# A change to a kernel

A Trainium2 kernel in raw Bass. Each change is traced through the code before it is run; then its result is given, and at the end why.

## The inputs

The reference program's inputs, by name, type and shape:

~~~text
x: float32 [3125, 256]
src: int32 [50000]
dst: int32 [50000]
edge_type_16: int32 [50000]
edge_weight1: float32 [50000, 1]
L0_gnn_w1: float32 [16, 128, 2, 2]
L0_gnn_loop_w1: float32 [256, 256]
L0_gnn_b1: float32 [256]
L0_gnn_w2: float32 [16, 128, 2, 2]
L0_gnn_loop_w2: float32 [256, 256]
L0_gnn_b2: float32 [256]
L0_ffn_Wr: float32 [256, 8]
L0_ffn_br: float32 [8]
L0_ffn_W1: float32 [8, 256, 256]
L0_ffn_b1: float32 [8, 256]
L0_ffn_g1: float32 [8, 256]
L0_ffn_be1: float32 [8, 256]
L0_ffn_m1: float32 [8, 256]
L0_ffn_v1: float32 [8, 256]
L0_ffn_W2: float32 [8, 256, 256]
L0_ffn_b2: float32 [8, 256]
L0_ffn_g2: float32 [8, 256]
L0_ffn_be2: float32 [8, 256]
L0_ffn_m2: float32 [8, 256]
L0_ffn_v2: float32 [8, 256]
L0_ffn_Wo: float32 [8, 256, 256]
L0_ffn_bo: float32 [8, 256]
L1_gnn_W1: float32 [256, 256]
L1_gnn_b1: float32 [256]
L1_gnn_W2: float32 [256, 256]
L1_gnn_att_src: float32 [256]
L1_gnn_att_dst: float32 [256]
L1_gnn_b2: float32 [256]
L1_ffn_Wr: float32 [256, 8]
L1_ffn_br: float32 [8]
L1_ffn_W1: float32 [8, 256, 512]
L1_ffn_b1: float32 [8, 512]
L1_ffn_W2: float32 [8, 512, 256]
L1_ffn_b2: float32 [8, 256]
L1_ffn_gamma: float32 [256]
L1_ffn_beta: float32 [256]
L2_gnn_W_self: float32 [256, 256]
L2_gnn_W_neigh: float32 [256, 256]
L2_ffn_Wg: float32 [256, 8]
L2_ffn_bg: float32 [8]
L2_ffn_W1: float32 [8, 256, 1024]
L2_ffn_b1: float32 [8, 1024]
L2_ffn_W2: float32 [8, 1024, 256]
L2_ffn_b2: float32 [8, 256]
L3_gnn_W1: float32 [256, 256]
L3_gnn_a1_src: float32 [4, 64]
L3_gnn_a1_dst: float32 [4, 64]
L3_gnn_b1: float32 [256]
L3_gnn_ln_g: float32 [256]
L3_gnn_ln_b: float32 [256]
L3_gnn_W2: float32 [256, 256]
L3_gnn_a2_src: float32 [1, 256]
L3_gnn_a2_dst: float32 [1, 256]
L3_gnn_b2: float32 [256]
L3_ffn_attention_mask: float32 [8, 1, 1, 256]
L3_ffn_wr: float32 [256, 1]
L3_ffn_br: float32 [1]
L3_ffn_w1: float32 [256, 1024]
L3_ffn_b1: float32 [1024]
L3_ffn_w2: float32 [1024, 256]
L3_ffn_b2: float32 [256]
~~~

## The kernel

This version passes the check below. Parts that the changes do not touch are left out, as marked.

~~~python
from contextlib import ExitStack
import numpy as np
import concourse.bass as bass
from concourse import mybir
ALU = mybir.AluOpType
ACT = mybir.ActivationFunctionType
AX = mybir.AxisListType.X
F32 = mybir.dt.float32
BF16 = mybir.dt.bfloat16
I32 = mybir.dt.int32
U32 = mybir.dt.uint32
F16 = mybir.dt.float16
U16 = mybir.dt.uint16
P = 128
# ... lines 15 to 17 left out
NPT = 125
NT = N // NPT
# ... lines 20 to 25 left out
KT = 440
NG = KT // G
RING = 5
UN = 5
GW = UN * NPT
# ... lines 31 to 35 left out
TB = 256
NB_X = 32
# ... lines 38 to 41 left out
        self.eng, self.sem, self.n = eng, sem, 0
# ... lines 43 to 55 left out
    for sem in sems:
# ... lines 57 to 61 left out
        self.eng, self.sem, self.i, self.per, self.n = eng, sem, i, per, 0
# ... lines 63 to 73 left out
class Phase:
    def __init__(self, nc, tag):
        self.nc, self.tag, self.ctx, self.sems = nc, tag, ExitStack(), []
# ... lines 77 to 85 left out
    def sb(self, name, shape, dt=F32):
        return self.ctx.enter_context(self.nc.sbuf_tensor(f"{self.tag}_{name}", shape, dt))
    def sem(self, name):
        self.sems.append(self.ctx.enter_context(self.nc.semaphore(f"{self.tag}_{name}")))
        return self.sems[-1]
    def by_rows(self, name, n):
        return [Net.ctx.enter_context(self.nc.semaphore(f"{self.tag}_{name}{h}")) for h in range(n)]
# ... lines 93 to 136 left out
def sort_edges(K, rec, addr):
    nc = K.nc
    with Phase(nc, "sort") as ph:
# ... lines 140 to 160 left out
        def _(sp):
# ... lines 162 to 169 left out
            slots = K.rec_dram[0:KT * P, :].rearrange("(p k) c -> p k c", p=P)
            sp.dma_start(slots, rec_sb[:, :, :]).then_inc(defaults, 16)
# ... lines 172 to 258 left out
def edge_rows(K):
    nc = K.nc
    with Phase(nc, "edge_rows") as ph:
# ... lines 262 to 282 left out
        def _(sp):
            slots = K.rec_dram[0:KT * P, :].rearrange("(p k) c -> p k c", p=P)
            sp.dma_start(rec_sb[:, :, :], slots).then_inc(loaded, 16)
# ... lines 286 to 288 left out
def relation_tables(K, tag, w_name, loop_name, pre, pre_steps, norm, scatter=None):
    nc = K.nc
    with Phase(nc, tag) as ph:
        loaded, prep, dchain = ph.sem("loaded"), ph.sem("prep"), ph.sem("dchain")
        s_pre, s_tr, s_xt, s_mm = ph.sem("pre"), ph.sem("tr"), ph.sem("xt"), ph.sem("mm")
# ... lines 294 to 299 left out
        bias = ph.sb("bias", [P, D])
# ... lines 301 to 312 left out
        def _(sp):
# ... lines 314 to 318 left out
            sp.dma_start(bias[:, :], K.inp["L0_gnn_b1"].partition_broadcast(P)).then_inc(loaded, 16)
# ... lines 320 to 334 left out
        def _(dve):
# ... lines 336 to 362 left out
            def rows(it, u):
# ... lines 364 to 366 left out
                pre(dve, turn, it * UN + u, u, xin[:, u, :], mv, bias).then_inc(s_pre, 1)
# ... lines 368 to 422 left out
        def _(pe):
# ... lines 424 to 433 left out
            with pe.Fori(0, NT // UN) as it:
                turn_rows(it, 0)
                for u in range(UN):
# ... lines 437 to 440 left out
                    for q in range(NQ - 1):
# ... lines 442 to 446 left out
                        pe.matmul(K.ps[:, banks[q % 4], :], xt[:, u, c, :],
                                  diag[:, c, rg * 4:rg * 4 + 4, :].rearrange("p r f -> p (r f)"),
                                  start=True, stop=True).then_inc(s_mm, 1)
                    for c in range(DC):
                        mm = pe.matmul(K.ps[:, 6, 0:D], xt[:, u, c, :], w_loop[:, c, :], start=c == 0, stop=c == DC - 1)
                    mm.then_inc(s_mm, 1)
def edge_sum_cells(K, tag, table, rows, weights, first, many):
# ... lines 454 to 457 left out
    with Phase(nc, tag) as ph:
        s_zeroed, s_hot, s_mm, s_free = (ph.sem(n) for n in ("zeroed", "hot", "mm", "free"))
        s_one, s_out, moved, stored = (ph.sem(n) for n in ("one", "out", "moved", "stored"))
# ... lines 461 to 479 left out
        def _(pool):
            pool.iota(columns_i, [[CW, CROWS], [1, CW]], base=0, channel_multiplier=0).then_inc(s_columned, 1)
            for g in range(NG):
                b = g % RING
                if g >= RING:
                    pool.wait_ge(s_mm, (g - RING + 1) * G + 1)
                for u in range(G):
                    k = g * G + u
                    pool.indirect_dma_start(rows_in[:, b, u, :], None, table,
                                            bass.IndirectOffsetOnAxis(rows[:, k:k + 1], 0)).then_inc(gathered[b], 16)
        @block.vector
        def _(dve):
# ... lines 492 to 500 left out
            for g in range(NG):
                b = g % RING
                if g >= RING:
                    dve.wait_ge(s_mm, (g - RING + 1) * G + 1)
# ... lines 505 to 513 left out
        def _(act):
# ... lines 515 to 521 left out
            for t in range(NT):
# ... lines 523 to 527 left out
                act.copy(K.acc[:, t, 0:D], sums(side)).then_inc(s_out, 1)
                for j in range(whole):
                    act.copy(stage[:, j * 4:j * 4 + 4, u, :], cells(side, j).rearrange("p (s n) -> p s n", n=NPT)).then_inc(s_out, 1)
                if rest:
                    act.copy(stage[:, whole * 4:many, u, :], others(side).rearrange("p (s n) -> p s n", n=NPT)).then_inc(s_out, 1)
                act.wait_ge(s_out, (t + 1) * outs)
# ... lines 534 to 539 left out
        def _(sp):
            for g in range(NT // UN):
                sp.wait_ge(s_out, (g + 1) * UN * outs)
# ... lines 543 to 546 left out
        def _(pe):
            pe.sem_inc(s_mm, 1)
            pe.sem_inc(s_free, 2)
            pe.wait_ge(s_zeroed, 2 * outs)
            for g in range(NG):
# ... lines 552 to 556 left out
                for q, tile in enumerate(tiles):
                    side = tile % 2
                    hold(pe, s_free, tile + 1)
                    for u in range(q * PAIR, q * PAIR + PAIR):
# ... lines 561 to 566 left out
                        pe.matmul(K.ps[:, bass.ds(side * 4 + 3, 1), 0:D].rearrange("p a n -> p (a n)"), hot[:, b, u, :], rows_in[:, b, u, :],
                                  start=False, stop=True, skip_group_check=True).then_inc(s_mm, 1)
def dense_sum(K, tag, rows, masks=False):
    nc = K.nc
    with Phase(nc, tag) as ph:
        s_wide, s_mm, s_out, s_bits, s_tr, s_flip = (ph.sem(n) for n in ("wide", "mm", "out", "bits", "tr", "flip"))
# ... lines 573 to 596 left out
        def _(act):
            act.sem_inc(s_mm, UN)
            with act.Fori(0, NT // UN) as g:
# ... lines 600 to 604 left out
                for u in range(UN):
                    hold(act, s_mm, (g + 1) * NT + UN)
                    act.copy(K.acc[0:NPT, g * UN + u, 0:D], K.ps[0:NPT, u, 0:D]).then_inc(s_out, 1)
# ... lines 608 to 638 left out
        def _(pe):
            pe.sem_inc(s_out, 1)
            pe.sem_inc(s_flip, 1)
            with pe.Fori(0, NT // UN) as g:
                for s in range(NT):
# ... lines 644 to 650 left out
                    mm.then_inc(s_mm, 1)
# ... lines 652 to 657 left out
def node_pass(K, tag, w_names, vectors, pre, norm=None, post=None, act_post=None, pool_post=None, keep_xt=False,
              keep_xn=False, gates=None, cols=0, scores=None, relu=False, early=None, ones_cols=None):
    nc = K.nc
    heads, src_name, dst_name = scores if scores is not None else (0, None, None)
# ... lines 662 to 665 left out
    with Phase(nc, tag) as ph:
        loaded, s_stats, s_aggr, s_var, s_rstd, s_inv = (ph.sem(n) for n in ("loaded", "stats", "aggr", "var", "rstd", "inv"))
        s_half, s_pre, s_tr, s_xt, s_mm = (ph.sem(n) for n in ("half", "pre", "tr", "xt", "mm"))
        s_post, s_apost, s_ppost, s_w, s_exp, s_sum = (ph.sem(n) for n in ("post", "apost", "ppost", "w", "exp", "sum"))
# ... lines 670 to 678 left out
        tools.logits, tools.marked, tools.top = (ph.sb(n, [P, NT, 8]) for n in ("logits", "marked", "top"))
# ... lines 680 to 714 left out
        def _(dve):
# ... lines 716 to 737 left out
            def weigh_vectors():
                dve.wait_ge(loaded, n_loads)
                f = D // heads
                for j, name in enumerate((src_name, dst_name)):
                    dve.tensor_tensor(prod[:, j, :, :], w_sb[:, :, 0:D], vec[name][:, :].unsqueeze(1).to_broadcast([P, DC, D]),
                                      ALU.mult).then_inc(s_w, 1)
                dve.wait_ge(s_w, 2)
                for j in range(2):
                    for c in range(DC):
                        dve.tensor_reduce(w_sb[:, c, D + j * heads:D + (j + 1) * heads],
                                          prod[:, j, c, :].rearrange("p (h f) -> p h f", h=heads), AX, ALU.add).then_inc(s_w, 1)
            def use(i):
                if gates is not None:
                    dve.wait_ge(s_mm, (i + 1) * UN)
# ... lines 752 to 775 left out
        def _(act):
# ... lines 777 to 782 left out
            for t in range(NT + LAG):
                if norm is not None and t % UN == 0 and 0 < t // UN < NT // UN - 1:
                    root(t // UN + 1)
                if t < NT:
                    act.wait_ge(s_tr, t + 1)
                    if products and not keep_xt and t >= XB:
                        act.wait_ge(s_mm, t - XB + 1)
                    source = ps_t(t).rearrange("p (c f) -> p c f", c=DC)
                    if relu:
                        act.activation(turned(t), source, ACT.Relu).then_inc(s_xt, 1)
                    else:
                        act.copy(turned(t), source).then_inc(s_xt, 1)
                if has_act and t >= LAG:
                    act.wait_ge(s_mm, t - LAG + 1)
# ... lines 797 to 810 left out
        def _(pe):
# ... lines 812 to 822 left out
            if scores is not None:
                pe.wait_ge(s_w, 2 + 2 * DC)
            for t in range(NT if products else 0):
# ... lines 826 to 833 left out
                mm.then_inc(s_mm, 1)
# ... lines 835 to 841 left out
class SoftmaxGates:
    exp = True
    def __init__(self, K, bias_name):
        self.K, self.bias_name = K, bias_name
# ... lines 846 to 851 left out
    def final(self, dve, link, ps, tools):
        logits, top = tools.logits[:, :, :], tools.top[:, :, 0]
        wide = [P, NT, 8]
        dve.tensor_tensor(logits, logits, top.unsqueeze(2).to_broadcast(wide), ALU.subtract).then_inc(tools.s_sum, 1)
# ... lines 856 to 859 left out
class TopTwoGates:
    exp = True
    def __init__(self, K, bias_name):
        self.K, self.bias_name = K, bias_name
    def batch(self, dve, link, i, ps, tools):
        tiles = range(i * UN, (i + 1) * UN)
        here = slice(i * UN, (i + 1) * UN)
# ... lines 867 to 873 left out
    def final(self, dve, link, ps, tools):
        logits, marked, top = tools.logits[:, :, :], tools.marked[:, :, :], tools.top[:, :, 0]
        wide = [P, NT, 8]
        dve.tensor_tensor(logits, logits, top.unsqueeze(2).to_broadcast(wide), ALU.subtract).then_inc(tools.s_sum, 1)
        dve.wait_ge(tools.s_exp, 1)
        link(dve.scalar_tensor_tensor(out=logits, in0=marked, scalar=-BIG, in1=logits, op0=ALU.is_equal, op1=ALU.mult))
# ... lines 880 to 885 left out
        self.K, self.bias_name = K, bias_name
# ... lines 887 to 891 left out
def dense_experts(K, tag):
# ... lines 893 to 896 left out
    with Phase(nc, tag) as ph:
        consts, prep, turned = ph.sem("consts"), ph.sem("prep"), ph.sem("turned")
        w_in = [ph.sem("w_in0"), ph.sem("w_in1")]
        s_one, s_h1, s_two, s_h2, s_out, s_add = (ph.sem(n) for n in ("one", "h1", "two", "h2", "out", "add"))
        s_bias, s_root = ph.sem("bias"), ph.sem("root")
# ... lines 902 to 911 left out
        B = {n: cst[:, i, :, :] for i, n in enumerate(order)}
# ... lines 913 to 917 left out
        def _(sp):
            for i, n in enumerate(order):
                rows = K.inp[f"L0_ffn_{n}"].rearrange("e (c p) -> (e c) p", p=P)
                dst = raw[i * ES:(i + 1) * ES, :] if i < 8 else raw2[(i - 8) * ES:(i - 7) * ES, :]
                sp.dma_start(dst, rows).then_inc(consts, 16)
            sp.dma_start(bo[:, :, :].rearrange("p e d -> p (e d)"),
                         K.inp["L0_ffn_bo"].rearrange("e d -> (e d)").partition_broadcast(P)).then_inc(consts, 16)
            with sp.Fori(0, NE // 2) as eo:
                for b in range(2):
                    ahead(sp, s_out, eo * (2 * NT) if b == 0 else eo * (2 * NT))
# ... lines 928 to 931 left out
        def _(dve):
# ... lines 933 to 947 left out
            with dve.Fori(0, NE) as e:
                with dve.Fori(0, NCH) as ch:
                    n = e * NT + ch * UN
                    for u in range(UN):
                        t = ch * UN + u
                        ahead(dve, s_out, n + u + 1)
# ... lines 954 to 957 left out
                        dve.scalar_tensor_tensor(out=K.x[:, t, :], in0=y[:, u % 2, :], scalar=K.gate[:, t, bass.ds(e, 1)],
                                                 in1=K.x[:, t, :], op0=ALU.mult, op1=ALU.add).then_inc(s_add, 1)
        @block.scalar
        def _(act):
# ... lines 962 to 966 left out
            with act.Fori(0, NE) as e:
                with act.Fori(0, NCH) as ch:
                    n = e * (NCH * 4) + ch * 4
                    for h in range(2):
                        for c in range(DC):
                            hold(act, s_one, n + h * 2 + c + 1)
                            ahead(act, s_two, n if h == 0 else n)
                            act.activation(h1[:, h, c, :], ps_one[h][c], ACT.Relu, bias=B["be1"][:, bass.ds(e, 1), c],
                                           scale=B["g1"][:, bass.ds(e, 1), c]).then_inc(s_h1, 1)
                    for h in range(2):
                        for c in range(DC):
                            ahead(act, s_two, n + h * 2 + c + 1)
                            ahead(act, s_out, e * NT + ch * UN)
                            act.activation(h2[:, c, h * HF:(h + 1) * HF], ps_two[h][c], ACT.Relu,
                                           bias=B["be2"][:, bass.ds(e, 1), c],
                                           scale=B["g2"][:, bass.ds(e, 1), c]).then_inc(s_h2, 1)
        @block.tensor
        def _(pe):
            start(pe, s_two, s_out)
# ... lines 986 to 989 left out
            with pe.Fori(0, NE // 2) as eo:
                for b in range(2):
                    hold(pe, w_in[b], (eo + 1) * 48)
                    with pe.Fori(0, NCH) as ch:
# ... lines 994 to 1012 left out
                        for u in range(UN):
# ... lines 1014 to 1019 left out
                            mm.then_inc(s_out, 1)
def heads_of(ap, heads):
    f = D // heads
    return ap[:, 0:heads * (f + 1)].rearrange("p (h f) -> p h f", h=heads)
def ones_of(K, heads):
    f = D // heads
    return K.acc[:, :, 0:heads * (f + 1)].rearrange("p t (h f) -> p t h f", h=heads)[:, :, :, f]
def attention_rows(K, heads):
    f = D // heads
    def act_post(act, t, ps, tools):
        return act.copy(heads_of(K.acc[:, t, :], heads)[:, :, 0:f], ps[:, 0:D].rearrange("p (h f) -> p h f", h=heads))
    return act_post
class AttentionInput:
    CELLS, MASKS = 3, 3
    def __init__(self, K, tag, scope):
        nc = K.nc
        self.K = K
        self.s_cell, self.s_mask = ([Net.ctx.enter_context(nc.semaphore(f"{tag}_{n}{b}")) for b in range(many)]
                                    for n, many in (("cell", self.CELLS), ("mask", self.MASKS)))
        self.cell = scope.enter_context(nc.sbuf_tensor(f"{tag}_cell", [P, self.CELLS, UN * GW + 1], U16))
        self.masks = scope.enter_context(nc.sbuf_tensor(f"{tag}_masks", [P, self.MASKS, N + 1], BF16))
# ... lines 1041 to 1043 left out
    def cell_in(self, sp, i):
        b, g, q = i % self.CELLS, i // UN % (NT // UN), i % UN
        sp.dma_start(self.cell[:, b, 0:UN * GW].rearrange("p (s n) -> p s n", n=GW),
# ... lines 1047 to 1052 left out
def dense_attention(K, tag, given, heads, loops, bias_name, relu=False, to_aux=False):
    nc = K.nc
    f, NG5 = D // heads, NT // UN
    NGR = heads * NG5
    NB, LOOKS = NGR * UN, heads * NT
    RB, CB3, MB = 4, given.CELLS, given.MASKS
    BAND = 4 * NPT
    W = f + 1
    across = W <= P
    MM, OUTS = (2, 2) if across else (UN, 2 * UN)
    def looks_by(b):
        return min(LOOKS, b + 8, 5 + 2 * (b + 1))
# ... lines 1065 to 1078 stand in the diff
        spare = K.aux[:, :, :].rearrange("p t d -> p (t d)")
        srow = [spare[:, h % 2 * N:(h % 2 + 1) * N] for h in range(heads)]
        sums = K.xt[:, :, :].rearrange("p c n -> p (c n)").rearrange("p (t d) -> p t d", d=D)
        block = ph.block()
        src, dst = [K.score_src[:, :, h] for h in range(heads)], [K.score_dst[:, :, h] for h in range(heads)]
        node_rows = [heads_of(K.acc[:, s, :], heads) for s in range(NT)]
        def five(a, g):
            return a[0:NPT, g * UN:(g + 1) * UN]
        def looped(b):
            g, q = b // UN % NG5, b % UN
            return q == g and g * UN < loops
        diags = [sum(looped(c) for c in range(b + 1)) for b in range(NB)]
        @block.sync
        def _(sp):
# ... lines 1093 to 1095 left out
            sp.dma_start(bias[:, :], K.inp[bias_name].partition_broadcast(P)).then_inc(s_bias, 16)
# ... lines 1097 to 1099 left out
            for b in range(CB3, NB + CB3):
                if b < NB:
                    sp.wait_ge(s_p, (b - CB3 + 1) * UN)
# ... lines 1103 to 1108 left out
        def _(dve):
            link = Chain(dve, step)
            def look(n):
# ... lines 1112 to 1115 left out
                dve.tensor_tensor_reduce(out=masks[0:NPT, n % MB, 0:N], in0=masks[0:NPT, n % MB, 0:N], in1=srow[h][0:NPT, :],
                                         scale=1.0, scalar=-BIG, op0=ALU.add, op1=ALU.max,
                                         accum_out=top[0:NPT, h, t:t + 1]).then_inc(s_max, 1)
            def shift(r):
                h, g = r // NG5, r % NG5
                t, m = five(top[:, h, :], g), five(low[:, h, :], g)
                dve.wait_ge(s_max, (r + 1) * UN)
                if g * UN < loops:
                    link(dve.tensor_tensor(t, t, five(src[h], g), ALU.max))
                link(dve.tensor_tensor(t, t, five(dst[h], g), ALU.add))
                link(dve.scalar_tensor_tensor(out=m, in0=t, scalar=0.2, in1=t, op0=ALU.mult, op1=ALU.max))
                if g * UN >= loops:
                    link(dve.scalar_tensor_tensor(out=m, in0=five(K.degree, g), scalar=0.0, in1=m, op0=ALU.is_gt, op1=ALU.mult))
                dve.scalar_tensor_tensor(out=m, in0=five(dst[h], g), scalar=0.2, in1=m, op0=ALU.mult,
# ... lines 1130 to 1144 stand in the diff
                        own = cell[0:NPT, b % CB3, u * (GW + NPT):u * (GW + NPT) + NPT]
                        ins = dve.tensor_tensor(own, own, K.ident[0:NPT, 0:NPT], ALU.add)
                    ins.then_inc(s_diag, 1)
            def weigh(b):
                parts = UN if b == 0 else 1
                dve.wait_ge(s_cell[b % CB3], (b // CB3 + 1) * 16)
                if looped(b):
                    dve.wait_ge(s_diag, diags[b])
                for i in range(parts):
                    n = UN // parts
                    dve.wait_ge(s_e, b * UN + (i + 1) * n)
                    here = ring[0:NPT, b % RB, i * n:(i + 1) * n, :].rearrange("p u n -> p (u n)")
                    dve.scalar_tensor_tensor(out=here, in0=here, scalar=1.0, in1=cell[0:NPT, b % CB3, i * n * GW:(i + 1) * n * GW],
                                             op0=ALU.min, op1=ALU.mult).then_inc(s_p, n)
            def finish(g):
                dve.wait_ge(s_out, ((heads - 1) * NG5 + g + 1) * OUTS)
# ... lines 1161 to 1164 left out
                link(dve.tensor_tensor(y.rearrange("p t (h f) -> p t h f", h=heads), y.rearrange("p t (h f) -> p t h f", h=heads),
                                       total[0:NPT, t, :].unsqueeze(3).to_broadcast([NPT, UN, heads, f]), ALU.mult))
                wide = bias[0:NPT, :].unsqueeze(1).to_broadcast([NPT, UN, D])
# ... lines 1168 to 1176 left out
            dve.tensor_scalar(dst8[0:NPT, :, 0:heads], K.score_dst[0:NPT, :, 0:heads], 0.8, None, ALU.mult).then_inc(s_parts, 1)
            dve.tensor_scalar(src8[0:NPT, :, 0:heads], K.score_src[0:NPT, :, 0:heads], 0.8, None, ALU.mult).then_inc(s_parts, 1)
            dve.tensor_scalar(src2[0:NPT, :, 0:heads], K.score_src[0:NPT, :, 0:heads], 0.2, None, ALU.mult).then_inc(s_parts, 1)
# ... lines 1180 to 1186 left out
            for b in range(NB):
                if b + 1 < NB:
# ... lines 1189 to 1196 left out
                if b % UN == 3 and b // UN > (heads - 1) * NG5:
                    dve.wait_ge(s_bias, 16)
                    finish(b // UN - (heads - 1) * NG5 - 1)
            finish(NG5 - 1)
        @block.scalar
        def _(act):
            def rows_out(r):
                act.wait_ge(s_wide, r + 1)
                if r >= 2:
                    act.wait_ge(s_w, (r - 1) * UN * UN)
                act.copy(rows[:, r % 2, :, 0:BAND], K.ps[:, 5:7, 0:BAND]).then_inc(s_rows, 1)
                act.copy(rows[:, r % 2, :, BAND:GW], K.ps[:, 7, 0:2 * NPT].rearrange("p (j n) -> p j n", j=2)).then_inc(s_rows, 1)
            def row_out(h, i, bank):
# ... lines 1210 to 1226 stand in the diff
                if across:
                    side = r % 2 * 2
                    if r > 0:
                        act.wait_ge(s_back, r)
                    act.copy(turned[0:W, 0:BAND], K.ps[0:W, side, 0:BAND]).then_inc(s_turned, 1)
                    act.wait_ge(s_mm, (r + 1) * NT * MM)
                    act.copy(turned[0:W, BAND:GW], K.ps[0:W, side + 1, 0:NPT]).then_inc(s_turned, 1)
                    return
                for u in range(UN):
                    act.wait_ge(s_mm, ((r + 1) * NT - 1) * UN + u + 1)
                    act.copy(sums[0:NPT, g * UN + u, h * f:(h + 1) * f], K.ps[0:NPT, u, 0:f]).then_inc(s_out, 1)
                    act.copy(total[0:NPT, g * UN + u, h:h + 1], K.ps[0:NPT, u, f:W]).then_inc(s_out, 1)
            def settle(r):
                h, g = r // NG5, r % NG5
                act.wait_ge(s_back, r + 1)
                back = K.ps[0:NPT, 4, 0:UN * W].rearrange("p (u w) -> p u w", w=W)
                act.copy(sums[0:NPT, g * UN:(g + 1) * UN, h * f:(h + 1) * f], back[:, :, 0:f]).then_inc(s_out, 1)
                act.copy(total[0:NPT, g * UN:(g + 1) * UN, h:h + 1], back[:, :, f:W]).then_inc(s_out, 1)
            act.activation(warm[:, :], K.ones[:, 0:1], ACT.Exp)
            for i in range(7):
# ... lines 1247 to 1259 stand in the diff
                    rows_out(r + 1)
# ... lines 1261 to 1268 stand in the diff
                    settle(r - 1)
            evict(NGR - 1)
            if across:
                settle(NGR - 1)
        @block.tensor
        def _(pe):
            def spread(r):
                h, g = r // NG5, r % NG5
                pe.wait_ge(s_top, r + 1)
                pe.wait_ge(s_rows, r * 2)
                for j, a in enumerate((dst8[:, :, h], low[:, h, :])):
                    for u in range(UN):
                        out = K.ps[:, 5 + j, u * NPT:(u + 1) * NPT] if u < 4 else K.ps[:, 7, j * NPT:(j + 1) * NPT]
                        mm = pe.matmul(out, a[0:NPT, g * UN + u:g * UN + u + 1].to_broadcast([NPT, P]), K.ident[0:NPT, 0:NPT],
                                       start=True, stop=True)
                mm.then_inc(s_wide, 1)
            def row(h, i, bank):
                for t in range(i * 4, min(i * 4 + 4, NT)):
                    mm = pe.matmul(K.ps[:, bank, t % 4 * NPT:(t % 4 + 1) * NPT], src[h][0:NPT, t:t + 1].to_broadcast([NPT, P]),
                                   K.ident[0:NPT, 0:NPT], start=True, stop=True)
                mm.then_inc(s_row, 1)
            def turn_back(r):
                pe.wait_ge(s_turned, (r + 1) * 2)
                if r > 0:
                    pe.wait_ge(s_out, r * OUTS)
# ... lines 1294 to 1299 left out
            pe.wait_ge(s_parts, 3)
            spread(0)
            for b in range(NB):
                r, q = b // UN, b % UN
                h, g = r // NG5, r % NG5
                for v in range(UN):
                    s = q * UN + v
                    pe.wait_ge(s_p, b * UN + (v + 1 if b == 0 else UN))
                    if across:
# ... lines 1309 to 1311 left out
                        pe.matmul(K.ps[0:W, side, 0:BAND], node_rows[s][0:NPT, h, :], ring[0:NPT, b % RB, v, 0:BAND],
                                  start=s == 0, stop=s == NT - 1).then_inc(s_mm, 1)
                        pe.matmul(K.ps[0:W, side + 1, 0:NPT], node_rows[s][0:NPT, h, :], ring[0:NPT, b % RB, v, BAND:GW],
                                  start=s == 0, stop=s == NT - 1).then_inc(s_mm, 1)
                        continue
                    for u in range(UN):
                        if s == 0 and r > 0:
                            pe.wait_ge(s_out, ((r - 1) * UN + u + 1) * 2)
                        pe.matmul(K.ps[0:NPT, u, 0:W], ring[0:NPT, b % RB, v, u * NPT:(u + 1) * NPT],
                                  node_rows[s][0:NPT, h, :], start=s == 0, stop=s == NT - 1).then_inc(s_mm, 1)
# ... lines 1322 to 1325 left out
                if q == 4 and g < 3 and h + 1 < heads:
                    pe.wait_ge(s_rows, (r + 2) * 2)
# ... lines 1328 to 1331 left out
def add_mean(K, tag):
    nc = K.nc
    with Phase(nc, tag) as ph:
# ... lines 1335 to 1338 left out
        def _(dve):
# ... lines 1340 to 1343 left out
            link(dve.tensor_tensor(sums, sums, weight[:, :].unsqueeze(2).to_broadcast([P, NT, D]), ALU.mult))
            dve.tensor_tensor(K.x[:, :, :], K.x[:, :, :], sums, ALU.add)
def degree_roots(K):
    nc = K.nc
    with Phase(K.nc, "dinv") as ph:
        a, b, loaded, s_wide, s_mm = (ph.sem(n) for n in ("a", "b", "loaded", "wide", "mm"))
        totals = ph.sb("totals", [NT, NT // UN, GW], U16)
        wide = ph.sb("wide", [NT, NT // UN, GW])
# ... lines 1352 to 1356 left out
        def _(pe):
# ... lines 1358 to 1361 left out
            mm.then_inc(s_mm, 1)
        @block.vector
        def _(dve):
            dve.wait_ge(loaded, 16)
            dve.tensor_copy(wide[:, :, :], totals[:, :, :]).then_inc(s_wide, 1)
            dve.wait_ge(s_mm, 1)
# ... lines 1368 to 1376 left out
def residual(K, tag, bias_name):
    nc = K.nc
    with Phase(nc, tag) as ph:
        loaded, step, cleared, x_loaded = ph.sem("loaded"), ph.sem("step"), ph.sem("cleared"), ph.sem("x_loaded")
        bias = ph.sb("bias", [P, D])
        block = ph.block()
        @block.sync
        def _(sp):
# ... lines 1385 to 1388 left out
            sp.dma_start(bias[:, :], K.inp[bias_name].partition_broadcast(P)).then_inc(loaded, 16)
        @block.vector
        def _(dve):
# ... lines 1392 to 1395 left out
            link(dve.tensor_tensor(K.aux[:, :, :], K.aux[:, :, :], bias[:, :].unsqueeze(1).to_broadcast([P, NT, D]), ALU.add))
            dve.wait_ge(x_loaded, 32)
            link(dve.tensor_tensor(K.x[:, :, :], K.x[:, :, :], K.aux[:, :, :], ALU.add))
def wide_experts(K, tag, turns, pairs, HC, act, load, target, beside=None):
# ... lines 1400 to 1403 left out
    with Phase(nc, tag) as ph:
        w_in = [ph.sem(f"w_in{b}") for b in range(pairs)]
        s_one, s_h, s_out, s_bias, s_add, s_index = (ph.sem(n) for n in ("one", "h", "out", "bias", "add", "index"))
# ... lines 1407 to 1423 left out
        def _(dve):
            start(dve, s_add, s_bias)
            with dve.Fori(0, turns) as eo:
                for b in range(pairs):
                    hold(dve, w_in[b], (eo + 1) * 64)
                    with dve.Fori(0, NCH) as ch:
                        n = (eo * pairs + b) * NT + ch * UN
                        if beside is not None:
                            turn = LoopChain(dve, bchain, ch, 2 * UN)
                            for u in range(UN):
                                beside(dve, turn, ch * UN + u)
                                ahead(dve, s_out, n + u + 1)
                                dve.tensor_tensor(target[:, ch * UN + u, :], ps_out[u % 2], b2[:, b, :], ALU.add).then_inc(s_bias, 1)
                            turn.end()
                        for u in range(UN if beside is None else 0):
                            t = ch * UN + u
                            ahead(dve, s_out, n + u + 1)
# ... lines 1441 to 1447 left out
        def _(sc):
            with sc.Fori(0, turns) as eo:
                for b in range(pairs):
                    hold(sc, w_in[b], (eo + 1) * 64)
                    with sc.Fori(0, NCH) as ch:
# ... lines 1453 to 1455 left out
                        for hc in range(HC):
                            for half in range(2):
                                hold(sc, s_one, n + hc * 2 + half + 1)
                                sc.activation(h[:, hc, half * HF:(half + 1) * HF], ps_one[(hc * 2 + half) % 4], act,
                                              bias=b1[:, b, hc:hc + 1]).then_inc(s_h, 1)
        @block.tensor
        def _(pe):
            start(pe, s_out)
            with pe.Fori(0, turns) as eo:
                for b in range(pairs):
                    hold(pe, w_in[b], (eo + 1) * 64)
                    with pe.Fori(0, NCH) as ch:
# ... lines 1468 to 1479 left out
                        for u in range(UN):
# ... lines 1481 to 1484 left out
                            mm.then_inc(s_out, 1)
def route_tokens(K, tag):
# ... lines 1487 to 1489 left out
    with Phase(nc, tag) as ph:
        step, counted, zeroed, scan = ph.sem("step"), ph.sem("counted"), ph.sem("zeroed"), ph.sem("scan")
        s_mask, s_slots, s_ring, filled, iota_done = (ph.sem(n) for n in ("mask", "slots", "ring", "filled", "iota_done"))
# ... lines 1493 to 1520 left out
        def _(dve):
# ... lines 1522 to 1525 left out
            dve.tensor_scalar(flat(mask), flat(K.gate), 0.0, real[:, 0:1], ALU.is_gt, ALU.mult).then_inc(s_mask, 1)
# ... lines 1527 to 1571 left out
        def _(pool):
            pool.iota(num_i[:, :], [[1, NB_X]], base=0, channel_multiplier=0).then_inc(iota_done, 1)
# ... lines 1574 to 1588 left out
def sorted_experts(K, tag, load, act, HC):
    nc = K.nc
    QT = TB // P
    with Phase(nc, tag) as ph:
        w_in, x_in = ([ph.sem(f"{n}{b}") for b in range(2)] for n in ("w_in", "x_in"))
        s_tr, s_xt, s_one, s_h, s_out, s_y, s_free = (ph.sem(n) for n in ("tr", "xt", "one", "h", "out", "y", "free"))
# ... lines 1595 to 1603 left out
        rows = K.sorted_x[0:NB_X * TB, :].rearrange("(n q p) d -> n p q d", q=QT, p=P)
        out_rows = K.sorted_y.rearrange("(n q p) d -> n p q d", q=QT, p=P)
        @block.sync
        def _(sp):
            with sp.Fori(0, NB_X // 2) as it:
                for b in range(2):
# ... lines 1610 to 1613 left out
                    sp.dma_start(xs[:, b, :, :], rows[bass.ds(n, 1)].rearrange("a p q d -> p (a q) d")).then_inc(x_in[b], 16)
# ... lines 1615 to 1619 left out
        def _(pe):
            pe.sem_inc(s_out, 2 * QT)
# ... lines 1622 to 1630 left out
            def products(it, b, last=False):
# ... lines 1632 to 1643 left out
                for q in range(QT):
# ... lines 1645 to 1648 left out
                    mm.then_inc(s_out, 1)
# ... lines 1650 to 1656 left out
        def _(sc):
            sc.sem_inc(s_h, 4)
            with sc.Fori(0, NB_X // 2) as it:
                for b in range(2):
# ... lines 1661 to 1663 left out
                    for hc in range(HC):
                        hold(sc, s_one, n * HC + hc + 1)
                        sc.activation(h[:, b, hc, :], ps_one[hc % 4], act, bias=b1[:, b, hc:hc + 1]).then_inc(s_h, 1)
# ... lines 1667 to 1698 left out
def combine_experts(K, tag):
    nc = K.nc
    PARTS = 5
    with Phase(nc, tag) as ph:
        s_ring, s_add, lchain = ph.sem("ring"), ph.sem("add"), ph.sem("lchain")
# ... lines 1704 to 1708 left out
        def _(pool):
            with pool.Fori(0, NT // PARTS) as it:
                for b in range(PARTS):
                    t = it * PARTS + b
                    hold(pool, s_add, t + 1)
                    pool.tensor_copy(ring_idx[:, b, :], K.slots[:, :, t]).then_inc(s_ring, 1)
# ... lines 1715 to 1790 left out
def add_normed(K, tag, gamma_name, beta_name):
    nc = K.nc
    with Phase(nc, tag) as ph:
# ... lines 1794 to 1807 left out
        def _(dve):
            dve.wait_ge(loaded, 32)
            with dve.Fori(0, NT // UN) as it:
# ... lines 1811 to 1815 left out
                rows = K.aux[:, bass.ds(it * UN, UN), :]
# ... lines 1817 to 1824 left out
def rank_rows(K, tag):
    nc = K.nc
    with Phase(nc, tag) as ph:
# ... lines 1828 to 1843 left out
        def _(dve):
# ... lines 1845 to 1847 left out
            dve.tensor_tensor(diag[:, :, :], eye, K.token_w[:, :].unsqueeze(2).to_broadcast(wide), ALU.mult).then_inc(s_diag, 1)
# ... lines 1849 to 1862 left out
def add_largest(K, tag, count):
    nc = K.nc
    with Phase(nc, tag) as ph:
        step = ph.sem("step")
        gate = ph.sb("gate", [P, NT])
# ... lines 1868 to 1877 left out
def add_normed(K, tag, gamma_name, beta_name):
    nc = K.nc
    with Phase(nc, tag) as ph:
# ... lines 1881 to 1894 left out
        def _(dve):
            dve.wait_ge(loaded, 32)
            with dve.Fori(0, NT // UN) as it:
# ... lines 1898 to 1902 left out
                rows = K.aux[:, bass.ds(it * UN, UN), :]
# ... lines 1904 to 1908 left out
                turn(dve.tensor_tensor(x_rows, x_rows, rows, ALU.add))
                turn.end()
            dve.tensor_tensor(K.x[:, :, :], K.x[:, :, :], beta[:, :].unsqueeze(1).to_broadcast([P, NT, D]), ALU.add)
def largest_gates(K, tag, count):
    nc = K.nc
    with Phase(nc, tag) as ph:
        step, lchain, s_row, s_copied, s_diag = (ph.sem(n) for n in ("step", "lchain", "row", "copied", "diag"))
        diag, rows = ph.sb("diag", [P, NT, NPT]), ph.sb("rows", [P, NT, NPT])
# ... lines 1917 to 1919 left out
        flat, flat_diag = rows[:, :, :].rearrange("p t n -> p (t n)"), diag[:, :, :].rearrange("p t n -> p (t n)")
# ... lines 1921 to 1932 left out
        def _(dve):
            link = Chain(dve, step)
            wide = [P, NT, NPT]
            eye = K.ident[:, 0:NPT].unsqueeze(1).to_broadcast(wide)
            dve.tensor_tensor(diag[:, :, :], eye, K.token_w[:, :].unsqueeze(2).to_broadcast(wide), ALU.mult).then_inc(s_diag, 1)
# ... lines 1938 to 1942 left out
            link(dve.tensor_tensor(diag[:, :, :], rows[:, :, :], eye, ALU.mult))
# ... lines 1944 to 1953 left out
            dve.scalar_tensor_tensor(out=K.gate[:, :, 0], in0=rank[:, :], scalar=float(count), in1=K.token_w[:, :],
                                     op0=ALU.is_lt, op1=ALU.mult)
def store(K, out):
    nc = K.nc
    with Phase(nc, "store") as ph:
# ... lines 1959 to 1961 left out
        def _(sp):
            rows = out.rearrange("(t p) d -> p t d", p=NPT)
            sp.dma_start(rows[0:112], K.x[0:112, :, :]).then_inc(stored, 16)
            sp.dma_start(rows[112:NPT], K.x[112:NPT, :, :]).then_inc(stored, 16)
            sp.wait_ge(stored, 32)
def relations(K, rel_rows, pre_hidden):
    spare = K.x[:, :, :].rearrange("p t d -> p (t d)")
    K.staged = spare.bitcast(U16)[:, 0:(NT - SPLIT) * GW]
    K.columns = spare.bitcast(F16)[:, 8200:8200 + CROWS * CPITCH].rearrange("p (r n) -> p r n", r=CROWS)
    K.src_part, K.cell = spare[:, 4920:4920 + KT], spare[:, 5360:5360 + KT]
# ... lines 1972 to 1975 left out
def build(nc, inp, out):
    K = Net()
    K.nc, K.inp = nc, inp
    ctx = ExitStack()
    with ctx:
        def sb(name, shape, dt=F32):
            return ctx.enter_context(nc.sbuf_tensor(name, shape, dt))
        Net.ctx = ctx
        Net.passed = {e.engine: ctx.enter_context(nc.semaphore(f"passed_{name}")) for name, e in (
            ("sp", nc.sync), ("act", nc.scalar), ("pe", nc.tensor), ("dve", nc.vector), ("pool", nc.gpsimd))}
        K.ps = ctx.enter_context(nc.psum_tensor("ps", [P, 8, 512], F32))
        K.x = sb("x_nodes", [P, NT, D])
        K.acc = sb("acc", [P, NT, TW])
        K.loop_out = K.aux = sb("aux", [P, NT, D])
        K.row_f, K.row_b = sb("row_f", [P, P]), sb("row_b", [P, P], BF16)
        K.col_f = sb("col_f", [P, 1])
        K.ident, K.ident_b = sb("ident", [P, P]), sb("ident_b", [P, P], BF16)
        K.before, K.ones = sb("before", [P, P]), sb("ones", [P, P])
        K.degree = sb("degree", [P, NT])
        K.cells = nc.dram_tensor("cells", [NT // UN, NT, P, GW], U16).ap()
        K.masks = nc.dram_tensor("masks", [NT, P, N], BF16).ap()
        K.rec_dram = nc.dram_tensor("rec_dram", [KT * P + EC, 4], F32).ap()
        K.rel_table = nc.dram_tensor("rel_table", [NPAD, R, D], F32).ap()
        K.dinv = sb("dinv", [P, NT])
        rel_rows = K.rel_table.rearrange("n r f -> (n r) f")
        setup(K)
        def pre_norm(dve, turn, t, u, xin, mv, bias):
            mean, root = (mv[:, bass.ds(t, 1), i] for i in range(2))
            return dve.tensor_scalar(xin, K.x[:, t, :], mean, root, ALU.subtract, ALU.mult)
        def pre_hidden(dve, turn, t, u, xin, mv, bias):
            turn(dve.tensor_tensor(xin, K.acc[:, t, 0:D], bias[:, :], ALU.add))
            turn(dve.tensor_tensor(xin, xin, K.loop_out[:, t, :], ALU.add))
            return dve.tensor_scalar(xin, xin, 0.0, None, ALU.max)
        with ExitStack() as edges:
            K.tile_of, K.rel_row = (edges.enter_context(nc.sbuf_tensor(n, [P, KT], I32)) for n in ("tile_of", "rel_row"))
            K.slot_dst, K.slot_w = (edges.enter_context(nc.sbuf_tensor(n, [P, KT], F32)) for n in ("slot_dst", "slot_w"))
            K.tile_end = edges.enter_context(nc.sbuf_tensor("tile_end", [P, NT], I32))
            with ExitStack() as scope:
                rec = scope.enter_context(nc.sbuf_tensor("rec", [P, EC, 4], F32))
                addr = scope.enter_context(nc.sbuf_tensor("addr", [P, EC], I32))
# ... lines 2016 to 2019 left out
        K.xt = sb("xt_nodes", [P, DC, NPAD])
        K.gate = sb("gate", [P, NT, 8])
# ... lines 2022 to 2024 left out
        K.score = sb("score", [P, NT, 8])
        K.score_src, K.score_dst = K.score[:, :, 0:4], K.score[:, :, 4:8]
        degree_roots(K)
        def scaled(dve, link, i, ps_y, s_mm, s_post, tools):
            for t in range(i * UN, (i + 1) * UN):
                dve.wait_ge(s_mm, t + 1)
# ... lines 2031 to 2039 left out
        with ExitStack() as scope:
# ... lines 2041 to 2045 left out
        K.pick = sb("pick", [P, 2], I32)
        node_pass(K, "prep1", [], [], normed(K), norm=lambda t: K.x[:, t, :], keep_xt=True, keep_xn=True)
        route_two(K, "route1")
        def load_picked(sp, eo, b, w1, w2, b1, b2, sem):
# ... lines 2050 to 2054 left out
            sp.dma_start(b2, K.inp["L1_ffn_b2"][one, :].to_broadcast([P, D])).then_inc(sem, 16)
        wide_experts(K, "ffn1", 1, 2, 4, ACT.Gelu, load_picked, K.aux)
        add_normed(K, "res1b", "L1_ffn_gamma", "L1_ffn_beta")
        def max_k(dve, link, i, ps_y, s_mm, s_post, tools):
# ... lines 2059 to 2071 left out
                                         op0=ALU.is_equal, op1=ALU.mult).then_inc(s_post, 1)
        def own_rows(act, t, ps, tools):
            if t >= UN:
                act.wait_ge(tools.s_ppost, t - UN + 1)
            return act.copy(tools.own[:, t % UN, :], ps[:, D:2 * D])
        def add_own(pool, t, tools):
            return pool.tensor_tensor(K.x[:, t, :], K.x[:, t, :], tools.own[:, t % UN, :], ALU.add)
        node_pass(K, "sage", ["L2_gnn_W_neigh", "L2_gnn_W_self"], [], normed(K), norm=lambda t: K.x[:, t, :],
# ... lines 2080 to 2087 stand in the diff
            one = bass.ds(e, 1)
            sp.dma_start(w1, K.inp["L2_ffn_W1"][one, :, :].rearrange("a (c p) n -> p (a c) n", p=P)).then_inc(sem, 16)
            sp.dma_start(w2, K.inp["L2_ffn_W2"][one, :, :].rearrange("a (c p) n -> p (a c) n", p=P)).then_inc(sem, 16)
            sp.dma_start(b1, K.inp["L2_ffn_b1"][one, :].rearrange("a (c p) -> p (a c)", p=P)).then_inc(sem, 16)
            sp.dma_start(b2, K.inp["L2_ffn_b2"][one, :].to_broadcast([P, D])).then_inc(sem, 16)
        node_pass(K, "prep2", ["L2_ffn_Wg"], [("L2_ffn_bg", 8)], normed(K), norm=lambda t: K.x[:, t, :],
                  keep_xn=True, gates=TopTwoGates(K, "L2_ffn_bg"), cols=8)
# ... lines 2095 to 2100 stand in the diff
            node_pass(K, "gat2", ["L3_gnn_W1"], [("L3_gnn_a1_src", D), ("L3_gnn_a1_dst", D)], normed(K),
                      norm=lambda t: K.x[:, t, :], act_post=attention_rows(K, 4), scores=(4, "L3_gnn_a1_src", "L3_gnn_a1_dst"),
                      early=given.first, ones_cols=ones_of(K, 4))
            dense_attention(K, "att2", given, 4, LOOPED, "L3_gnn_b1", to_aux=True)
        def mid_norm(dve, i, tiles, row, tools):
            for t in tiles:
                dve.scalar_tensor_tensor(out=row(t), in0=K.aux[:, t, :], scalar=tools.mv[:, t, 0:1], in1=tools.vec["L3_gnn_ln_g"][:, :],
# ... lines 2108 to 2111 left out
        with ExitStack() as scope:
# ... lines 2113 to 2117 left out
        K.token_w = sb("token_w", [P, NT])
# ... lines 2119 to 2125 left out
        with ExitStack() as scope:
            def scoped(name, shape, dt=F32):
                return scope.enter_context(nc.sbuf_tensor(name, shape, dt))
# ... lines 2129 to 2135 left out
def kernel(**inputs):
# ... lines 2137 to 2142 left out
    for name, value in inputs.items():
# ... lines 2144 to 2147 left out
        inp[name] = nc.dram_tensor(f"in_{name}", list(a.shape), _mybir.dt.from_np(a.dtype), kind="ExternalInput").ap()
# ... lines 2149 to 2152 left out
~~~

## The check

Each version is built for the chip and then run in the instruction-level simulator with its race detector on. The run must end, and the outputs must be finite and agree with the reference within bounds. A version can fail by a data race, a semaphore race, a deadlock, NaN or inf, wrong values, a read of memory that it has not written, or a refusal by the build. The simulator fills memory that was never written with NaN and refuses most reads of bytes that still belong to an earlier tile.

## Change 1, to the kernel above

~~~diff
--- before.py
+++ after.py
@@ -1065,14 +1065,15 @@
     with Phase(nc, tag) as ph:
         s_cell, s_mask, cell, masks = given.s_cell, given.s_mask, given.cell, given.masks
         s_row, s_rowed, s_max, s_top, s_wide, s_rows = (ph.sem(n) for n in ("row", "rowed", "max", "top", "wide", "rows"))
-        s_z, s_w, s_e, s_p, s_mm, s_out = (ph.sem(n) for n in ("z", "w", "e", "p", "mm", "out"))
+        s_w, s_e, s_p, s_mm, s_out = (ph.sem(n) for n in ("w", "e", "p", "mm", "out"))
         s_diag, step, s_bias = ph.sem("diag"), ph.sem("step"), ph.sem("bias")
         ring = ph.sb("ring", [P, RB, UN, GW])
         warm = ph.sb("warm", [P, 1])
         if across:
             s_turned, s_back, turned = ph.sem("turned"), ph.sem("back"), ph.sb("turned", [P, GW])
-        rows = ph.sb("rows", [P, 2, 2, GW])
-        top, low = ph.sb("top", [P, heads, NT]), ph.sb("low", [P, heads, NT])
+        rows, both = ph.sb("rows", [P, 2, 2, GW]), ph.sb("both", [P, GW])
+        idle = K.gate[:, :, :].rearrange("p t e -> p (t e)")
+        top, low = (idle[:, j * 4 * NT:(j * 4 + heads) * NT].rearrange("p (h t) -> p h t", h=heads) for j in range(2))
         src8, src2, dst8 = (ph.sb(n, [P, NT, 4]) for n in ("src8", "src2", "dst8"))
         s_parts = ph.sem("parts")
         bias, total = ph.sb("bias", [P, D]), ph.sb("total", [P, NT, heads])
@@ -1130,15 +1131,19 @@
                                          op1=ALU.subtract).then_inc(s_top, 1)
             def lower(b):
                 r = b // UN
-                parts = UN if b == 0 else 1
+                h = r // NG5
                 if b % UN == 0:
                     dve.wait_ge(s_rows, (r + 1) * 2)
-                for i in range(parts):
-                    n = UN // parts
-                    dve.wait_ge(s_z, b * UN + (i + 1) * n)
-                    here = ring[0:NPT, b % RB, i * n:(i + 1) * n, :]
-                    dve.tensor_tensor(here, here, rows[0:NPT, r % 2, 1, :].unsqueeze(1).to_broadcast([NPT, n, GW]),
-                                      ALU.add).then_inc(s_w, n)
+                    dve.wait_ge(s_parts, 3)
+                    if b > 0:
+                        dve.wait_ge(s_w, b * UN)
+                    link(dve.tensor_tensor(both[0:NPT, :], rows[0:NPT, r % 2, 0, :], rows[0:NPT, r % 2, 1, :], ALU.add))
+                for u in range(UN):
+                    if b >= RB:
+                        dve.wait_ge(s_mm, ((b - RB) * UN + u + 1) * MM)
+                    t = b % UN * UN + u
+                    dve.scalar_tensor_tensor(out=ring[0:NPT, b % RB, u, :], in0=both[0:NPT, :], scalar=src8[0:NPT, t, h:h + 1],
+                                             in1=rows[0:NPT, r % 2, 1, :], op0=ALU.add, op1=ALU.max).then_inc(s_w, 1)
                 if looped(b):
                     dve.wait_ge(s_cell[b % CB3], (b // CB3 + 1) * 16)
                     for u in range(UN):
@@ -1210,17 +1215,6 @@
                 tiles = min(4, NT - i * 4)
                 act.wait_ge(s_row, h * 7 + i + 1)
                 act.copy(srow[h][:, i * BAND:i * BAND + tiles * NPT], K.ps[:, bank, 0:tiles * NPT]).then_inc(s_rowed, 1)
-            def bend(b):
-                r = b // UN
-                h = r // NG5
-                if b % UN == 0:
-                    act.wait_ge(s_rows, (r + 1) * 2)
-                for u in range(UN):
-                    s = b % UN * UN + u
-                    if b >= RB:
-                        act.wait_ge(s_mm, ((b - RB) * UN + u + 1) * MM)
-                    act.activation(ring[0:NPT, b % RB, u, :], rows[0:NPT, r % 2, 0, :], ACT.Relu,
-                                   bias=src8[0:NPT, s, h:h + 1]).then_inc(s_z, 1)
             def evict(r):
                 h, g = r // NG5, r % NG5
                 act.wait_ge(s_mm, (r + 1) * NT * MM - (MM - 1))
@@ -1247,13 +1241,11 @@
                 row_out(0, i, i)
             act.wait_ge(s_parts, 3)
             rows_out(0)
-            bend(0)
-            bend(1)
             for b in range(NB):
                 r, q = b // UN, b % UN
                 h, g = r // NG5, r % NG5
                 for u in range(UN):
-                    act.wait_ge(s_w, b * UN + (u + 1 if b == 0 else UN))
+                    act.wait_ge(s_w, b * UN + u + 1)
                     here = ring[0:NPT, b % RB, u, :]
                     act.activation(here, here, ACT.Exp, bias=src2[0:NPT, q * UN + u, h:h + 1]).then_inc(s_e, 1)
                 if q == 3 and r + 1 < NGR:
@@ -1261,8 +1253,6 @@
                 if q == 1 and g in (1, 2, 3) and h + 1 < heads:
                     for j in range(3 if g < 3 else 1):
                         row_out(h + 1, (g - 1) * 3 + j, 5 + j)
-                if b + 2 < NB:
-                    bend(b + 2)
                 if q == RB - 3 and r > 0:
                     evict(r - 1)
                 if across and q == RB - 2 and r > 0:
@@ -2080,8 +2070,9 @@
                   post=max_k, act_post=own_rows, pool_post=add_own)
         dense_sum(K, "sum4", K.aux)
         add_mean(K, "res2")
-        K.slots, K.slot_gate = sb("slots", [P, 2, NT], I32), sb("slot_gate", [P, 2, NT])
-        K.block_expert = sb("block_expert", [P, NB_X], I32)
+        routed = ExitStack()
+        K.slots, K.slot_gate = (routed.enter_context(nc.sbuf_tensor(n, [P, 2, NT], dt)) for n, dt in (("slots", I32), ("slot_gate", F32)))
+        K.block_expert = routed.enter_context(nc.sbuf_tensor("block_expert", [P, NB_X], I32))
         K.sorted_x = nc.dram_tensor("sorted_x", [NB_X * TB + 2 * NPAD, D], F32).ap()
         K.sorted_y = nc.dram_tensor("sorted_y", [NB_X * TB, D], F32).ap()
         def load_expert(sp, e, w1, w2, b1, b2, sem):
@@ -2095,6 +2086,7 @@
         route_tokens(K, "route2")
         sorted_experts(K, "ffn2", load_expert, ACT.Gelu, 8)
         combine_experts(K, "join2")
+        routed.close()
         LOOPED = 1250 // NPT
         with ExitStack() as scope:
             given = AttentionInput(K, "att2", scope)
~~~

### Trace

**Step 1. The diff, hunk by hunk.**
- Hunk 1, `dense_attention` buffers: semaphore `s_z` goes. `both` [P, GW] is added. `top` and `low` become views of `K.gate` instead of own tensors.
- Hunk 2, DVE `lower(b)`: forms `both` once per row group, then five `scalar_tensor_tensor` into `ring`. Waits on `s_parts`, `s_w` and `s_mm` are added; `s_w` gets +1 per tile.
- Hunk 3, ACT: `bend` is removed, with its waits on `s_rows` and `s_mm`.
- Hunk 4, ACT loop: `bend(0)` and `bend(1)` go; the Exp waits for `b * UN + u + 1`.
- Hunk 5: `bend(b + 2)` goes.
- Hunk 6: `K.slots`, `K.slot_gate` and `K.block_expert` move to an ExitStack `routed`.
- Hunk 7: `routed.close()` after "join2".

**Step 2. Is the arithmetic the same?** Before: ring = relu(rows0 + src8), then + rows1. Now `both` = rows0 + rows1 and ring = max(both + src8, rows1). Since relu(a) + l = max(a + l, l), they agree apart from rounding. The tile index `t = b % UN * UN + u` and head h = r // NG5 match `bend`'s `s` and `h`. Exp still adds `src2`.

**Step 3. Is the new instruction legal?** `ring`, `both`, `src8` and `rows` are F32 in SBUF and start at partition 0, so the quadrant rule for two SBUF inputs is met. The scalar is [NPT, 1]. Shapes are [125, 625] throughout.

**Step 4. `both` has one buffer. Can it be overwritten under a reader?** At b = 5, DVE waits `s_w` >= 25. Each of b = 0..4 gave 5, so all 25 readers have finished. At b = 20 the wait is 100, and at the last group, b = NB - 5, it is (NB - 5) * 5, again all earlier tiles. At b = 0 there is no earlier reader. Does the first reader see the new data? The Trainium skill says of the Vector engine that its drain does not make a same-engine read after write safe, so a semaphore is needed. The sum is wrapped in `link`. The body of `Chain` is left out; in `shift`, `link(...)` on `t` is directly followed by a read of `t`, so passing code uses it for exactly this case.

**Step 5. `rows`, two slots.** `rows_out(r)` waits `s_w` >= (r - 1) * 25 for r >= 2. For r = 2 that is 25, every tile of group 0, and the `both` sum of group 0 precedes those tiles through `link`. The new DVE read of plane 0 is therefore covered. DVE's reads wait `s_rows` >= (r + 1) * 2, both copies of that group.

**Step 6. `ring`, four slots.** b = 4, u = 0 waits `s_mm` >= 1 * MM. With `across`, MM = 2 and each (b, v) gives two increments; otherwise MM = UN with five. u = 4 waits 5 * MM, all of batch 0. The last batch waits on NB - 5 in the same form. PE issued those matmuls after `s_p`, `weigh` came after `s_e`, and Exp after `s_w`, so the old ACT and DVE writes to the slot are finished too. For b < 4 the slot is new.

**Step 7. Increments of `s_w`, `s_e`, `s_p`.** Exp (b, u) waits b * 5 + u + 1, and DVE raises exactly that with tile u: b = 0 gives 1..5, b = 7 gives 36..40. `weigh` is unchanged. All `s_w` increments come from one FIFO engine. No printed wait on `s_z` remains.

**Step 8. Deadlock?** `lower(b)` now waits for batch b - 4 on `s_mm`. Previously it waited `s_z`, which `bend(b)` raised only after that same wait, so the dependency already existed. `s_parts` 3 comes from DVE itself; the old `lower(0)` depended on ACT, which had waited `s_parts` 3, so its call must follow those three instructions. At b = 5r + 4, `lower(5r + 5)` needs `rows_out(r + 1)`, which ACT runs after Exp of 5r + 3, already lowered; the old `bend(5r + 5)` stood after the same call. No new cycle appears.

**Step 9. Did `bend` carry other orders?** `weigh(b)` still needs Exp(b), and ACT passed every `bend` up to b + 1 before Exp(b), so edges through `s_p` are as before. What could be lost is an edge ACT → `s_z` → `lower` → `shift` → `s_top` → `spread`, concerning `row_out` reads of banks 5 to 7 at q == 1. PE after `s_p` of a q = 2 batch is already behind Exp(q = 2), which ACT issues after `row_out`; completion of that Exp implies completion of the reads on ACT's strict FIFO. The place of `spread(r + 1)` and any `s_rowed` wait are in left-out lines, so this remains a small open risk. `srow` reuse goes through `s_max`, `shift` and `s_wide`, none of which used `bend`.

**Step 10. `K.gate` as `top` and `low`.** The tensor is [P, 25, 8], 200 words. `top` takes 0..100, `low` 100..200 with four heads; with one head, 0..25 and 100..125. They are disjoint and in bounds. Is the gate live? prep2 writes it, route2 reads it into slots, and join2 ends before gat2. gat2 passes no `gates`. `top` is written by `accum_out` before `shift` reads it (`s_max`), and `low` by `shift` before `spread` (`s_top`). Partitions 125 to 127 are neither written nor read through these views. A later reader of old gate columns is not printed.

**Step 11. `routed.close()`.** Printed users are route2, ffn2 and join2, all before it. No lasting SBUF tensor is printed between opening and close, so the release is in stack order. `given` is allocated afterwards, and its early load runs in gat2. Later uses of `K.slots` are not printed.

**Step 12. Space.** The views imply NT = 25, D = 256, NPAD = 3200 and TW at least 260. Persistent: x, aux, xt 76,800; acc 26,000; small tensors 4,372; total 107,172. `given`: 2 * 18,756 = 37,512. Phase: ring 50,000, rows 10,000, both 2,500, turned 2,500, src8/src2/dst8 1,200, bias 1,024, total 400, warm 4 = 67,628. Sum 212,312 against about 212,800: about 500 bytes left. Rounding each tensor to 32 bytes adds about 360, still inside. Without the 800 bytes of `top`/`low` and 528 of routing tensors it would exceed. The one-head call has no `turned`. Persistent tensors in left-out lines could use up the margin, so this sum is not complete.

**Step 13. Weighing.** No printed line shows a fault. The riskiest new access is the single `both` buffer, closed by `dve.wait_ge(s_w, b * UN)` and `link`; the ring write is closed by the moved `s_mm` wait. What remains is the thin space margin, then the unseen place of `spread`. The forecast is that the version should pass, with a build refusal for space the likeliest alternative.

Verdict before the run: it passes the check (chance of passing: 83 in 100).

### Result

The version passed the check. It also gave the right result on a Trainium2 chip.

## Why change 1 passed

A near version failed with a data race:

~~~text
RaceCondition: Single-core race (core 0)
WRITE(att1_both) without proper synchronization with prior op READ(att1_both) which is DVE instruction #4323, but this WRITE is only synchronized with DVE instructions through #4318.
[cut]
~~~

From that version to this one:

~~~diff
--- before.py
+++ after.py
@@ -1136,4 +1136,6 @@
                     dve.wait_ge(s_rows, (r + 1) * 2)
                     dve.wait_ge(s_parts, 3)
+                    if b > 0:
+                        dve.wait_ge(s_w, b * UN)
                     link(dve.tensor_tensor(both[0:NPT, :], rows[0:NPT, r % 2, 0, :], rows[0:NPT, r % 2, 1, :], ALU.add))
                 for u in range(UN):
~~~

The easiest place to break is the single buffer `both`. Each group's first `lower(b)` rewrites it after five batches of `scalar_tensor_tensor` have read it. `dve.wait_ge(s_w, b * UN)` closes this. Every tile increments `s_w` once, so at b = 5 the wait for 25 covers all 25 readers of group 0, and the same form holds for each later group. `link` wraps the sum, and the `s_mm` wait moved from `bend` still guards reuse of the four `ring` slots.

The near version differs only in lacking that wait. Its message names the write of `att1_both` and a prior read by DVE #4323, while the write was synchronized with DVE only through #4318. The gap is five, so the uncovered reads are likely the five tiles of the preceding `lower`. Waits on `s_e` could cover only tiles whose Exp had already been awaited. The call order is left out, so the exact batch is likely, not printed.

The rule comes from the message: the checker wants a wait or an explicit drain even between a read and a later write on the Vector engine. The Trainium skill's Vector page measures stale data for same-engine read after write, and reports no such measurement for this write after read. Whether the near version would harm a chip: not run.

The trace in hindsight. The forecast was right. Step 4 decided it: it asked whether one `both` buffer could be overwritten under a reader, and closed it with the `s_w` wait, whose counts 25 and 100 recount correctly. Step 12's sum recounts to 212,312 bytes, about 500 below the limit of about 208 KiB, and its rounding to 360.

Step 10 traced the life of `K.gate` only around "gat2"; the message shows that `att1` also runs this phase, and its liveness there was not checked. `Chain`, the places of `lower` and `spread`, other persistent tensors and later users of old gate columns or routing tensors rested on left-out lines. The pass settles for the simulator that the build has space and that no race, deadlock or wrong value arose there; the chip run adds a right result.

To carry over. When a per-group intermediate moves into a single buffer in raw Bass, check that a wait or an explicit drain before its next write shows every earlier reader complete, even when readers and writer share the Vector engine, because the race detector asks for it.
